# A change to a kernel

A Trainium2 kernel in raw Bass. Each change is traced through the code before it is run; then its result is given, and at the end why.

## The inputs

From the reference program:

~~~python
kernel_name = 'mk_flamingo_gated_d1_seqx_r4_60c537'
~~~

The reference program's inputs, by name, type and shape:

~~~text
x: float32 [4, 512, 256]
ctx_512: float32 [4, 512, 128]
g_xattn: float32 [1]
g_ffn: float32 [1]
L0_xattn_Wk: float32 [256, 256]
L0_xattn_bk: float32 [256]
L0_xattn_Wq: float32 [256, 256]
L0_xattn_bq: float32 [256]
L0_xattn_Wv: float32 [256, 256]
L0_xattn_bv: float32 [256]
L0_xattn_Wck: float32 [128, 256]
L0_xattn_bck: float32 [256]
L0_xattn_Wcq: float32 [256, 256]
L0_xattn_bcq: float32 [256]
L0_xattn_Wcv: float32 [128, 256]
L0_xattn_bcv: float32 [256]
L0_xattn_Wp: float32 [256, 256]
L0_xattn_bp: float32 [256]
L0_ffn_Wg: float32 [256, 8]
L0_ffn_Ws1: float32 [256, 512]
L0_ffn_Ws3: float32 [256, 512]
L0_ffn_Ws2: float32 [512, 256]
L0_ffn_We1: float32 [8, 256, 512]
L0_ffn_We3: float32 [8, 256, 512]
L0_ffn_We2: float32 [8, 512, 256]
~~~

## The kernel

This version passes the check below. Parts that the changes do not touch are left out, as marked.

~~~python
from contextlib import ExitStack
import concourse.bass as bass
import numpy as np
from concourse import mybir
F32 = mybir.dt.float32
BF16 = mybir.dt.bfloat16
I32 = mybir.dt.int32
ALU = mybir.AluOpType
ACT = mybir.ActivationFunctionType
AX = mybir.AxisListType.X
P = 128
BATCH, SEQ, DM, DC = 4, 512, 256, 128
HEADS, HD = 16, 16
EXPERTS, FF, TOPK = 8, 512, 2
KT = DM // P
QT = SEQ // P
TOK = BATCH * SEQ
NTILE = TOK // P
G = 4
SLOTS = 6
ROWS = HD * SLOTS
STACKED = ROWS + 2
SCALE = float(HD) ** -0.5
EPS = 1e-5
NEG = -1e30
RTILES = (TOK * TOPK + EXPERTS * (P - 1)) // P
XW = DM + 2
FT = FF // P
TR_BANK = (0, 1, 2)
MM_BANK, MM_RING = 4, 4
A_BANK = 0
B_BANK = 4
O_BANK, MISC_BANK = 6, 7
DOWN_BANK = 6
OUTPUTS = [("split", 0, 0), ("split", 0, 1), ("split", 1, 0), ("split", 1, 1), ("value", 0, 0), ("value", 0, 1),
           ("split", 2, 0), ("split", 2, 1), ("split", 3, 0), ("split", 3, 1), ("value", 1, 0), ("value", 1, 1)]
NSPLIT = sum(o[0] == "split" for o in OUTPUTS)
NVALUE = len(OUTPUTS) - NSPLIT
SPLIT_RING = 4
Q_PARTS = (0, 0, 0, 1, 1, 2)
K_PARTS = (0, 1, 2, 0, 1, 0)
def build(nc, x, ctx_in, w_proj, w_cross, w_out, part_bias, row_params, Wg, Ws1, Ws3, Ws2, We1, We3, We2, out):
    with ExitStack() as ctx:
        def sb(name, shape, dt=F32):
            return ctx.enter_context(nc.sbuf_tensor(name, shape, dt))
        def sem(name):
            return ctx.enter_context(nc.semaphore(name))
        stacks = nc.dram_tensor("stacks", [BATCH, 4, 3, HD, HEADS, SEQ], BF16).ap()
        maxrows = nc.dram_tensor("maxrows", [BATCH * G, 2, G * QT, 2, P], BF16).ap()
        shared_rows = nc.dram_tensor("shared_rows", [TOK, DM], F32).ap()
        routed_rows = nc.dram_tensor("routed_rows", [RTILES * P, XW], F32).ap()
        ps = ctx.enter_context(nc.psum_tensor("ps", [P, 8, 512], F32))
# ... lines 53 to 56 left out
        before = sb("before", [P, P])
# ... lines 58 to 69 left out
        V = sb("V", [P, BATCH, 2, QT, DM])
        NW = EXPERTS + 1
# ... lines 72 to 74 left out
        def cut(words):
            at[0] += words
            assert at[0] <= w_words
            return arena[:, at[0] - words:at[0]]
        stk = cut(G * 4 * G * SEQ // 2).bitcast(BF16).rearrange("p (s t h q) -> p s t h q", s=G, t=4, h=G)
        ONE_PAIR = float(np.uint32(0x3F803F80).view(np.float32))
        stk_pairs = arena[ROWS:STACKED, 0:G * 4 * G * SEQ // 2].rearrange("p (s y t w) -> p s y t w", s=G, y=2, t=2)
        def key_ones(half):
            return stk_pairs[:, 2 * half:2 * half + 2, :, 1].rearrange("p s y w -> p (s y) w")
        prob_words = cut(4 * G * SEQ)
        prob = prob_words.rearrange("p (s h q) -> p s h q", s=4, h=G)
# ... lines 86 to 92 left out
        def cut2(words):
            at2[0] += words
            assert at2[0] <= s2_words, at2[0]
            return arena2[:, at2[0] - words:at2[0]]
# ... lines 97 to 116 left out
        Y = cut2(QT * DM).rearrange("p (t c) -> p t c", t=QT)
        YT = cut2(KT * SEQ).rearrange("p (k t) -> p k t", k=KT)
# ... lines 119 to 126 left out
        yout = cut2(2 * DM).rearrange("p (r c) -> p r c", r=2)
# ... lines 128 to 130 left out
        rt = V[:, :, :, :, :].rearrange("p b y q c -> p (b y q c)")[:, NTILE * XW:]
        rat = [0]
        def rcut(words):
            rat[0] += words
            assert rat[0] <= BATCH * 2 * QT * DM - NTILE * XW
            return rt[:, rat[0] - words:rat[0]]
        NE = NTILE * EXPERTS
        def rcut3():
            return rcut(NE).rearrange("p (n e) -> p n e", n=NTILE)
# ... lines 140 to 155 left out
        NC_I = max(RTILES, NTILE, EXPERTS)
# ... lines 157 to 168 left out
        def ahead(name, n):
            return sem(name), n
# ... lines 171 to 188 left out
        STACK_DMAS = 16 * 4 * 3
# ... lines 190 to 192 left out
        a_maxed, AMAX0 = ahead("a_maxed", 2)
# ... lines 194 to 199 left out
        b_scores = sem("b_scores")
        exp_done, EXP0 = ahead("exp_done", 2)
# ... lines 202 to 218 left out
        xT_ready, XT0 = ahead("xT_ready", 1)
        up_done, UP0 = ahead("up_done", 4)
        tanh_done = sem("tanh_done")
        gated_ready = sem("gated_ready")
        hid_ready, HID0 = ahead("hid_ready", 2)
        ht_done = sem("ht_done")
        hT_ready, HT0 = ahead("hT_ready", 1)
        down_done, DOWN0 = ahead("down_done", 2)
        yout_ready, YO0 = ahead("yout_ready", 2)
        row_out = sem("row_out")
        ROW0 = 32
        pool_waited = sem("pool_waited")
        dve_waited = sem("dve_waited")
        row_added = sem("row_added")
        add_turn, ADD0 = ahead("add_turn", 2)
        assert RTILES % (BATCH - 1) == 0
        PAD_TILES = RTILES // (BATCH - 1)
        routed_tiles = routed_rows.rearrange("(t p) c -> p t c", p=P)
        x_tiles = x.rearrange("(n p) c -> p n c", p=P)
        ctx_tiles = ctx_in.rearrange("(n p) c -> p n c", p=P)
        out_tiles = out.rearrange("(n p) c -> n p c", p=P)
        block = ctx.enter_context(nc.Block())
        def key_tile(v):
            y, j = (1, v) if v < QT else (0, v - QT)
            return y, j, (0 if y else P * j)
        def a_unit(k):
            y, r = (1, k) if k < 8 else (0, k - 8)
            qt, pair = r // 2, r % 2
            return y, qt, pair, (SEQ if y else P * (qt + 1))
        JOBS = [("max", 0), ("prev", "y"), ("prev", "yt0"), ("prev", "yt1"), ("prev", "z0"), ("y", 0, 1), ("prev", "z1"),
                ("max", 1), ("y", 0, 0), ("y", 1, 1),
                ("max", 2), ("y", 1, 0), ("prev", "rt0"), ("prev", "rt1"), ("prev", "logits"), ("y", 2, 1),
                ("max", 3), ("y", 2, 0), ("y", 3, 1)]
        PREV_JOBS = [j for j in JOBS if j[0] == "prev"]
        def job(b, *what):
            if isinstance(b, int) and b == BATCH:
                return len(JOBS) * BATCH - len(PREV_JOBS) + PREV_JOBS.index(what)
            n = JOBS.index(what)
            if isinstance(b, int) and b == 0:
                return 1 + [j for j in JOBS if j not in PREV_JOBS].index(what)
            if isinstance(b, int) and b == BATCH - 1 and n > JOBS.index(("max", G - 1)):
                n -= 1
            return len(JOBS) * b + n + 1 - len(PREV_JOBS)
        @block.sync
        def _(sp):
            for b in range(BATCH):
                sp.dma_start(xall[:, 4 * b:4 * b + 4, :], x_tiles[:, 4 * b:4 * b + 4, :]).then_inc(x_in[b], 16)
                if b == 0:
                    sp.dma_start(ctx_sb, ctx_tiles).then_inc(ctx_loaded, 16)
            for r in range(SPLIT_RING):
                sp.sem_inc(parts_out[r], PARTS0)
            sp.sem_inc(mrow_out, MROW0)
            sp.sem_inc(row_out, ROW0)
            per_batch = 16 * (NSPLIT // SPLIT_RING)
            def load_stack(b, g):
                for t in range(4):
                    at_slot = 0
                    for run in (((0, 0, 0), (1, 1), (2,)) if t % 2 == 0 else ((0, 1, 2), (0, 1), (0,))):
                        dst = stk[HD * at_slot:HD * (at_slot + len(run)), g, t]
                        if len(set(run)) == 1:
                            src = stacks[b, t, run[0], :, G * g:G * g + G].rearrange("d h q -> d (h q)").unsqueeze(
                                0).to_broadcast([len(run), HD, G * SEQ])
                        else:
                            src = stacks[b, t, run[0]:run[-1] + 1, :, G * g:G * g + G].rearrange("s d h q -> (s d) (h q)")
                        sp.dma_start(dst.rearrange("p h q -> p (h q)"), src).then_inc(stack_in[g], 16)
                        at_slot += len(run)
# ... lines 285 to 299 left out
            def max_rows(u, r, g):
                sp.wait_ge(mrow_ready, u + 1)
                sp.dma_start(maxrows[u].rearrange("y c s q -> (y c) s q"), mrow[:, r]).then_inc(mrow_out, 16)
                sp.wait_ge(mrow_out, MROW0 + 16 * (u + 1))
                for y in range(2):
                    sp.dma_start(stk[ROWS:STACKED, g, 2 * y].rearrange("o h (t q) -> o (h t) q", t=QT),
                                 maxrows[u, y].rearrange("c s q -> s c q")).then_inc(max_in[g], 16)
# ... lines 307 to 321 left out
            sh = shared_rows.rearrange("(n p) c -> n p c", p=P)
            ro = routed_rows.rearrange("(n p) c -> n p c", p=P)
            sp.wait_ge(shared_in, 16)
            for t in range(4):
                sp.dma_start(xrow[:, t, 0:DM], sh[t]).then_inc(row_in[t], 16)
            sp.wait_ge(av_done, AV0 + 8 * G * BATCH)
            for t in range(NTILE):
                r = t % 4
                sp.wait_ge(yout_ready, YO0 + t + 1)
                sp.dma_start(out_tiles[t], yout[:, r % 2]).then_inc(row_out, 16)
                if t + 4 < NTILE:
                    sp.wait_ge(shared_in, 16 * ((t + 4) // QT + 1))
                    sp.dma_start(xrow[:, r, 0:DM], sh[t + 4]).then_inc(row_in[r], 16)
                else:
                    if r == 0:
                        sp.wait_ge(scattered, 16 * 2 * NTILE)
                    sp.dma_start(xrow[:, r], ro[r]).then_inc(row_in[r], 16)
                if t < EXPERTS:
                    sp.dma_start(w13[:, t, 0], We1[t].rearrange("(k p) f -> p k f", p=P)).then_inc(expert_w_in, 16)
                    sp.dma_start(w13[:, t, 1], We3[t].rearrange("(k p) f -> p k f", p=P)).then_inc(expert_w_in, 16)
                    sp.dma_start(w2[:, t], We2[t].rearrange("(k p) n -> p k n", p=P)).then_inc(expert_w_in, 16)
            with sp.Fori(0, (RTILES - 4) // 4) as i:
                for r in range(4):
                    sp.wait_ge(add_turn, ADD0 + 4 * i + r + 1)
                    sp.dma_start(xrow[:, r], ro[4 * i + r + 4]).then_inc(row_in[r], 16)
            for t in range((RTILES - 4) // 4 * 4 + 4, RTILES):
                sp.wait_ge(add_turn, ADD0 + t - 4 + 1)
                sp.dma_start(xrow[:, t % 4], ro[t]).then_inc(row_in[t % 4], 16)
            sp.wait_ge(row_out, ROW0 + 16 * NTILE)
            sp.wait_ge(dummy_out, 16)
            sp.wait_ge(row_added, 16 * RTILES)
        @block.scalar
        def _(act):
            for t in range(4):
                act.dma_start(wproj[:, t], w_proj[:, t]).then_inc(proj_in[t], 16)
                if t == 0:
                    act.dma_start(bias[:], part_bias).then_inc(bias_in, 16)
                if t == 1:
# ... lines 360 to 362 left out
            act.dma_start(wg_sb[:], Wg.rearrange("(k p) n -> p k n", p=P)).then_inc(late_in, 16)
            for s, n in ((trT_ready, TRT0), (split_high, HIGH0), (exp_done, EXP0), (o_copied, OC0), (xT_ready, XT0),
                         (hT_ready, HT0)):
                act.sem_inc(s, n)
            act.wait_ge(bias_in, 16)
            def copy_transposes(b, k):
                act.wait_ge(tr_done, TR0 + 3 * b + k + 1)
                dst = xnT[:, k] if k < 2 else ctxT
                act.copy(dst, ps[:, TR_BANK[k]]).then_inc(trT_ready, 1)
            def projections_batch(b, last):
                n = 0
                for i, (kind, t, half) in enumerate(OUTPUTS):
# ... lines 375 to 386 left out
                    act.wait_ge(split_rest, REST0 + NSPLIT * b + n - 1)
                    act.activation(q32[:, n % 2], bank, ACT.Identity,
                                   bias=bias[:, t, half:half + 1]).then_inc(split_high, 1)
                    act.wait_ge(parts_out[r], PARTS0 + 16 * (NSPLIT // SPLIT_RING * b + n // SPLIT_RING))
                    act.activation(parts[:, r, 0], bank, ACT.Identity,
                                   bias=bias[:, t, half:half + 1]).then_inc(split_high, 1)
                    n += 1
            copy_transposes(0, 0)
            copy_transposes(0, 1)
            with act.Fori(0, BATCH - 1) as b:
                projections_batch(b, False)
            projections_batch(BATCH - 1, True)
            act.wait_ge(row_params_in, 16)
            act.activation(tanh_g[:], gates_g, ACT.Tanh).then_inc(tanh_ready, 1)
            def high_rows(b, u, r, *what):
                act.wait_ge(misc_ready, MR0 + (job(b, *what) if what else 0) + 1)
                if what:
                    act.wait_ge(mrow_out, MROW0 + 16 * (u - 1))
                act.activation(mrow[:, r, 0], ps[0:32, MISC_BANK, 0:P], ACT.Copy, scale=-1.0).then_inc(mrow_high, 1)
            def exponentials(b, g, v):
                y, j, q0 = key_tile(v)
                step = 8 * (G * b + g) + v
                act.wait_ge(av_done, AV0 + step - 3)
                for h in range(G):
                    act.wait_ge(b_scores, 4 * step + h + 1)
                    act.activation(prob[:, v % 4, h, q0:SEQ], ps[:, B_BANK + h % 2, q0:SEQ], ACT.Exp,
                                   scale=SCALE).then_inc(exp_done, 1)
            def copy_o(b, g, y):
                u = G * b + g
                act.wait_ge(av_done, AV0 + 8 * u + (4 if y else 8))
                if g:
                    act.wait_ge(misc_ready, MR0 + job(b, "y", g - 1, y) + 1)
                elif not (isinstance(b, int) and b == 0):
                    act.wait_ge(misc_ready, MR0 + (job(b - 1, "y", G - 1, 1) if y else job(b, "prev", "y")) + 1)
                act.copy(osb[:, y], ps[:, O_BANK]).then_inc(o_copied, 1)
            def columns_out(b, name):
                act.wait_ge(misc_ready, MR0 + job(b, "prev", name) + 1)
                act.copy(YT[:, int(name[-1])], ps[:, MISC_BANK]).then_inc(misc_free, 1)
            def router_exp(b):
                act.wait_ge(misc_ready, MR0 + job(b, "prev", "logits") + 1)
                act.activation(expz[:, bass.ds(QT * (b - 1), QT)].rearrange("p n e -> p (n e)"),
                               ps[:, MISC_BANK, 0:QT * EXPERTS], ACT.Exp, scale=-1.0).then_inc(misc_free, 1)
            def store_rows(b):
                act.wait_ge(xr_ready, QT * b)
                act.dma_start(shared_rows.rearrange("(n p) c -> p n c", p=P)[:, bass.ds(QT * (b - 1), QT)],
                              xr[:, NTILE - QT:NTILE, 0:DM] if b is BATCH else xstage).then_inc(shared_in, 16)
            def attention_batch(b, first, last):
                for g in range(G):
                    for v in range(8):
# ... lines 436 to 450 left out
            high_rows(0, 0, 0)
            attention_batch(0, True, False)
            with act.Fori(1, BATCH - 1) as b:
                attention_batch(b, False, False)
            attention_batch(BATCH - 1, False, True)
            copy_o(BATCH - 1, G - 1, 0)
            def copy_rows(t, r):
                act.wait_ge(xt_done, t + 1)
                act.wait_ge(up_done, UP0 + 2 * t - 2)
                act.copy(xT[:, r % 2].rearrange("p k t -> p (k t)"), ps[:, 0, 0:DM]).then_inc(xT_ready, 1)
            def tanh(t, r):
                act.wait_ge(up_done, UP0 + 2 * t + 1)
                act.wait_ge(hid_ready, HID0 + t - 1)
                act.activation(th[:, r % 2], ps[:, 1 + r % 2], ACT.Tanh, scale=0.5).then_inc(tanh_done, 1)
            def copy_hidden(t, r):
                act.wait_ge(ht_done, t + 1)
                act.wait_ge(down_done, DOWN0 + t - 1)
                act.copy(hT[:, r % 2].rearrange("p f t -> p (f t)"), ps[:, 5]).then_inc(hT_ready, 1)
            def routed_out(rt, r):
                act.wait_ge(down_done, DOWN0 + NTILE + rt + 1)
                act.wait_ge(add_turn, ADD0 + rt - 1)
                act.activation(yout[:, r % 2], ps[:, DOWN_BANK, 0:DM], ACT.Copy,
                               scale=xrow[:, r, DM + 1:DM + 2]).then_inc(yout_ready, 1)
            def step(t, r, todo):
                if todo >= 3:
                    copy_rows(t + 2, r + 2)
                if todo >= 2:
                    tanh(t + 1, r + 1)
                copy_hidden(t, r)
            copy_rows(0, 0)
            copy_rows(1, 1)
            tanh(0, 0)
            for t in range(NTILE):
                step(t, t % 4, 3)
                if t == 0:
                    columns_out(BATCH, "yt0")
                    columns_out(BATCH, "yt1")
                if t == 3:
                    store_rows(BATCH)
                    columns_out(BATCH, "rt0")
                    columns_out(BATCH, "rt1")
                if t == 4:
                    router_exp(BATCH)
            act.wait_ge(row_out, ROW0 + 16 * NTILE)
            with act.Fori(0, (RTILES - 2) // 4) as i:
                for r in range(4):
                    step(NTILE + 4 * i + r, r, 3)
                    routed_out(4 * i + r, r)
            for rt in range((RTILES - 2) // 4 * 4, RTILES):
                step(NTILE + rt, rt % 4, min(3, RTILES - rt))
                routed_out(rt, rt % 4)
        @block.vector
        def _(dve):
            for s, n in ((split_rest, REST0), (split_low, LOW0), (value_ready, VAL0), (a_maxed, AMAX0),
                         (misc_free, MISC0), (hid_ready, HID0), (yout_ready, YO0)):
                dve.sem_inc(s, n)
            dve.memset(eps_c[:], EPS).then_inc(rstd_const, 1)
            dve.memset(minus_half[:], -0.5).then_inc(rstd_const, 1)
# ... lines 509 to 517 left out
            def low_part(b, n):
                r = n % SPLIT_RING
                dve.wait_ge(split_rest, REST0 + NSPLIT * b + n + 1)
                dve.wait_ge(split_mid, NSPLIT * b + n + 1)
                dve.tensor_tensor(parts[:, r, 2], rest[:, n % 2], parts[:, r, 1], ALU.subtract).then_inc(split_low, 1)
            def normalize_x(b):
                dve.wait_ge(rstd_step, 2 * b + 2)
                dve.wait_ge(tr_done, TR0 + 3 * b - 1)
                for t in range(4):
                    dve.tensor_scalar(xn[:, t], xall[:, 4 * b + t], mv[:, 4 * b + t, 0:1], rstd[:, bass.ds(4 * b + t, 1)],
                                      ALU.subtract, ALU.mult).then_inc(xn_ready, 1)
            def projections_batch(b, last):
                n = m = 0
                for i, (kind, t, half) in enumerate(OUTPUTS):
# ... lines 532 to 557 left out
            def unit_max(u, r, k):
                y, qt, pair, keys = a_unit(k)
                dve.wait_ge(a_scores, 16 * u + k + 1)
                slot = A_BANK + 2 * (k % 2)
                dve.tensor_reduce(maxes[:, r, y, 2 * pair:2 * pair + 2, qt], ps[:, slot:slot + 2, 0:keys], AX,
                                  ALU.max).then_inc(a_maxed, 1)
            def middle_rows(u, r):
                dve.wait_ge(mrow_high, u + 1)
                dve.scalar_tensor_tensor(out=mrow[:, r, 1], in0=ps[0:32, MISC_BANK, 0:P], scalar=-1.0, in1=mrow[:, r, 0],
                                         op0=ALU.mult, op1=ALU.subtract).then_inc(mrow_ready, 1)
                dve.wait_ge(mrow_ready, u + 1)
                dve.sem_inc(misc_free, 1)
            def normalize(u, y, number):
                dve.wait_ge(misc_ready, MR0 + number + 1)
                rows = ps[:, MISC_BANK].rearrange("p (q h c) -> p q h c", q=QT, h=G)
                done = 2 * u + (1 if y else 2)
                dve.reciprocal(recip[:, y], rows[:, :, :, HD]).then_inc(recip_done, 1)
                dve.wait_ge(recip_done, done)
                dve.wait_ge(y_added, YA0 + u)
                dve.tensor_tensor(ynorm[:, y], rows[:, :, :, 0:HD],
                                  recip[:, y].unsqueeze(3).to_broadcast([P, QT, G, HD]), ALU.mult).then_inc(ynorm_ready, 1)
                dve.wait_ge(ynorm_ready, done)
                dve.sem_inc(misc_free, 1)
            def residual(b, half):
                dve.wait_ge(misc_ready, MR0 + job(b, "prev", f"z{half}") + 1)
                dve.wait_ge(xb_ready, b)
                tiles = xall[:, bass.ds(QT * (b - 1) + 2 * half, 2)]
                dve.scalar_tensor_tensor(out=tiles, in0=ps[:, MISC_BANK].rearrange("p (t c) -> p t c", t=2),
                                         scalar=tanh_g[:, 0:1], in1=tiles, op0=ALU.mult, op1=ALU.add).then_inc(misc_free, 1)
            def second_stats(b):
                dve.wait_ge(misc_free, MISC0 + job(b, "prev", "z1") + 1)
                dve.sem_inc(dve_waited, 1)
                for t in range(QT):
                    dve.bn_stats(stats[:, t], xall[:, QT * (b - 1) + t]).then_inc(stats2_done, 1)
                for t in range(QT):
                    dve.wait_ge(stats2_done, QT * (b - 1) + t + 1)
                    dve.sem_inc(dve_waited, 1)
                    dve.bn_aggr(mv[:, t], stats[:, t]).then_inc(aggr2_done, 1)
            def second_rows(b, half):
                dve.wait_ge(v_staged, G * b)
                dve.wait_ge(rstd2_step, 2 * b)
                for t in range(2 * half, 2 * half + 2):
                    n = QT * (b - 1) + t
                    dve.tensor_scalar(xr[:, n, 0:DM] if b is BATCH else xstage[:, t], xall[:, n], mv[:, t, 0:1],
                                      rstd[:, t:t + 1], ALU.subtract, ALU.mult).then_inc(xr_ready, 1)
            def attention_batch(b, first, last):
                for g in range(G):
                    for v in range(8):
# ... lines 606 to 633 left out
            def chain(ins):
                steps_done[0] += 1
                ins.then_inc(route_step, 1)
                dve.wait_ge(route_step, steps_done[0])
            def over_e(t):
                return t.unsqueeze(2).to_broadcast([P, NTILE, EXPERTS])
# ... lines 640 to 664 left out
            def assign_slots():
# ... lines 666 to 673 left out
                chain(dve.tensor_tensor_scan(ends, ones_e, ntiles, 0.0, ALU.mult, ALU.add))
                chain(dve.tensor_tensor(passed, tile_no.unsqueeze(2).to_broadcast([P, RTILES, EXPERTS]),
                                        ends.unsqueeze(1).to_broadcast([P, RTILES, EXPERTS]), ALU.is_ge))
                chain(dve.tensor_reduce(emap_f, passed, AX, ALU.add))
                dve.tensor_scalar(emap, emap_f, float(EXPERTS - 1), None, ALU.min).then_inc(emap_ready, 1)
# ... lines 679 to 688 left out
            def hidden(t, r):
                a, b_ = ps[:, 1 + r % 2], ps[:, 3 + r % 2]
                dve.wait_ge(tanh_done, t + 1)
                dve.scalar_tensor_tensor(out=gated[:, r % 2], in0=th[:, r % 2], scalar=1.0, in1=a, op0=ALU.add,
                                         op1=ALU.mult).then_inc(gated_ready, 1)
                dve.wait_ge(gated_ready, t + 1)
                dve.wait_ge(up_done, UP0 + 2 * t + 2)
                dve.tensor_tensor(hid[:, r % 2], gated[:, r % 2], b_, ALU.mult).then_inc(hid_ready, 1)
            def shared_out(t, r):
                dve.wait_ge(down_done, DOWN0 + t + 1)
                dve.wait_ge(row_out, ROW0 + 16 * (t - 1))
                dve.scalar_tensor_tensor(out=yout[:, r % 2], in0=ps[:, DOWN_BANK, 0:DM], scalar=ffn_c[:, 0:1],
                                         in1=xall[:, t], op0=ALU.mult, op1=ALU.add).then_inc(yout_ready, 1)
            hidden(0, 0)
            for t in range(NTILE):
                hidden(t + 1, t + 1)
                if t == 1:
                    residual(BATCH, 0)
                shared_out(t, t)
                if t == 1:
# ... lines 709 to 715 left out
                if t == 5:
                    assign_slots()
            with dve.Fori(0, (RTILES - 2) // 4) as i:
                for r in range(4):
                    hidden(NTILE + 4 * i + r + 1, r + 1)
            for rt in range((RTILES - 2) // 4 * 4 + 1, RTILES):
                hidden(NTILE + rt, rt % 4)
        @block.gpsimd
        def _(pool):
# ... lines 725 to 743 left out
            def alone():
                pool.sem_inc(pool_waited, 1)
            for c in range(BATCH):
                pool.wait_ge(aggr_done, 4 * (c + 1))
# ... lines 748 to 771 left out
            def add_types(b, g):
                u = G * b + g
                pool.wait_ge(ynorm_ready, 2 * u + 2)
                if g == 0 and not (isinstance(b, int) and b == 0):
                    pool.wait_ge(misc_ready, MR0 + job(b, "prev", "yt1") + 1)
                cols = Y[:, :, G * HD * g:G * HD * (g + 1)].rearrange("p q (h d) -> p q h d", h=G)
                pool.tensor_tensor(cols, ynorm[:, 0], ynorm[:, 1], ALU.add).then_inc(y_added, 1)
            def second_rstd(b):
                pool.wait_ge(aggr2_done, QT * b)
                alone()
                r_b = rstd[:, 0:QT]
                pool.tensor_tensor(r_b, mv[:, 0:QT, 1], eps_c[:].to_broadcast([P, QT]),
                                   ALU.add).then_inc(rstd2_step, 1)
                pool.wait_ge(rstd2_step, 2 * b - 1)
                alone()
                pool.tensor_tensor(r_b, r_b, minus_half[:].to_broadcast([P, QT]), ALU.pow).then_inc(rstd2_step, 1)
            def attention_batch(b, first):
                for g in range(G):
# ... lines 790 to 801 left out
                    for v in range(4, 8):
                        _y, j, q0 = key_tile(v)
                        pool.wait_ge(exp_done, EXP0 + 4 * (8 * u + v) + 4)
                        alone()
                        diag = prob[:, v % 4, :, q0:q0 + P]
# ... lines 807 to 823 left out
            pool.tensor_scalar(steps, consts_i[:, 0:NTILE], float(P), None, ALU.mult).then_inc(row_tail, 1)
            pool.tensor_scalar(tile_no, consts_i[:, 0:RTILES], 1.0, None, ALU.mult).then_inc(row_tail, 1)
            pool.memset(ones_e, 1.0).then_inc(row_tail, 1)
            pool.memset(restart, 1.0).then_inc(row_tail, 1)
# ... lines 828 to 835 left out
            for k in range(2):
                pool.wait_ge(slots_ready, k + 1)
                if k:
                    pool.wait_ge(scattered, 16 * NTILE)
                pool.tensor_copy(xr[:, :, DM + 1], wts[:, k]).then_inc(row_tail, 1)
                pool.wait_ge(row_tail, 7 + k)
                for n in range(NTILE):
                    pool.indirect_dma_start(out=routed_rows[:, :], out_offset=bass.IndirectOffsetOnAxis(
                        ap=slot_i[:, k, n:n + 1].bitcast(mybir.dt.uint32), axis=0), in_=xr[:, n, :], in_offset=None).then_inc(scattered, 16)
            pool.wait_ge(row_out, ROW0 + 16 * NTILE)
            pool.wait_ge(dummy_out, 16)
            def add_rows(rt, r):
                pool.wait_ge(yout_ready, YO0 + NTILE + rt + 1)
                alone()
                pool.indirect_dma_start(out=out[:, :], out_offset=bass.IndirectOffsetOnAxis(
                    ap=xrow[:, r, DM:DM + 1].bitcast(mybir.dt.uint32), axis=0), in_=yout[:, r % 2], in_offset=None,
                    compute_op=ALU.add).then_inc(row_added, 16)
                pool.wait_ge(row_added, 16 * (rt + 1))
                pool.sem_inc(add_turn, 1)
            with pool.Fori(0, RTILES // 4) as i:
                for r in range(4):
                    add_rows(4 * i + r, r)
            for rt in range(RTILES // 4 * 4, RTILES):
                add_rows(rt, rt % 4)
        @block.tensor
        def _(pe):
            for s, n in ((tr_done, TR0), (mm_done, MM0), (misc_ready, MR0), (av_done, AV0),
                         (up_done, UP0), (down_done, DOWN0)):
                pe.sem_inc(s, n)
            pe.wait_ge(consts_ready, 11)
            def to_columns(b, k):
                pe.wait_ge(trT_ready, TRT0 + 3 * b + k - 2)
                src = xn if k < 2 else ctx_b
                for t in range(QT):
                    mm = pe.transpose(ps[:, TR_BANK[k], P * t:P * t + P], src[:, t, P * (k % 2):P * (k % 2) + P], ident[:])
                mm.then_inc(tr_done, 1)
            WEIGHT_ORDER = [("split", 0), ("split", 1), ("split", 2), ("value", 0), ("split", 3)]
            SPLITS = [i for i, o in enumerate(OUTPUTS) if o[0] == "split"]
            VALUES = [i for i, o in enumerate(OUTPUTS) if o[0] == "value"]
            def x_to_columns(b):
                pe.wait_ge(xn_ready, 4 * b + 4)
                to_columns(b, 0)
                to_columns(b, 1)
            def projections_batch(b, last):
                for i, (kind, t, half) in enumerate(OUTPUTS):
                    if i == 4:
# ... lines 882 to 902 left out
                    else:
                        for s in range(2):
                            tok = slice(P * (2 * half + s), P * (2 * half + s) + P)
                            dst = bank[:, DM * s:DM * s + DM]
                            if t == 0:
                                for k in range(KT):
                                    mm = pe.matmul(dst, xnT[:, k, tok], wproj[:, 3, k], start=k == 0, stop=k == KT - 1)
                            else:
                                mm = pe.matmul(dst, ctxT[:, tok], wcross[:, 1], start=True, stop=True)
                    mm.then_inc(mm_done, 1)
            x_to_columns(0)
            with pe.Fori(0, BATCH - 1) as b:
                projections_batch(b, False)
            projections_batch(BATCH - 1, True)
            pe.wait_ge(late_in, 32)
            def score_unit(u, b, g, k):
                y, qt, pair, keys = a_unit(k)
                pe.wait_ge(a_maxed, AMAX0 + 16 * u + k - 1)
                slot = A_BANK + 2 * (k % 2)
                for s in range(2):
                    h = 2 * pair + s
                    mm = pe.matmul(ps[:, slot + s, 0:keys], stk[0:ROWS, g, 2 * y, h, P * qt:P * qt + P],
                                   stk[0:ROWS, g, 2 * y + 1, h, 0:keys], start=True, stop=bool(y))
                    if not y:
                        mm = pe.matmul(ps[:, slot + s, keys - P:keys], ident_b[:], causal_b[:], start=False, stop=True)
                mm.then_inc(a_scores, 1)
            def key_scores(b, g, v, heads):
                y, j, q0 = key_tile(v)
                for h in heads:
                    pe.wait_ge(exp_done, EXP0 + 4 * (8 * (G * b + g) + v) + h - 1)
                    pe.matmul(ps[:, B_BANK + h % 2, q0:SEQ], stk[0:STACKED, g, 2 * y + 1, h, P * j:P * j + P],
                              stk[0:STACKED, g, 2 * y, h, q0:SEQ], start=True, stop=True).then_inc(b_scores, 1)
            def times_values(b, g, v):
                y, j, q0 = key_tile(v)
                u = G * b + g
                if v == 0:
                    pe.wait_ge(v_staged, u + 1)
                if j == 0:
                    pe.wait_ge(o_copied, OC0 + 2 * u + (0 if y else 1))
                pe.wait_ge(exp_done, EXP0 + 4 * (8 * u + v) + 4)
                if not y:
                    pe.wait_ge(masked, 4 * u + j + 1)
                for h in range(G):
                    mm = pe.matmul(ps[32 * h:32 * h + 32, O_BANK, q0:SEQ], vaug[:, g % 2, v, h], prob[:, v % 4, h, q0:SEQ],
                                   start=j == 0, stop=j == QT - 1)
                mm.then_inc(av_done, 1)
            def max_to_rows(u, r, wait_job):
                pe.wait_ge(a_maxed, AMAX0 + 16 * u + 16)
                pe.wait_ge(misc_free, MISC0 + wait_job)
                pe.transpose(ps[0:32, MISC_BANK, 0:P], maxes[:, r].rearrange("p y h q -> p (y h q)"),
                             ident[:]).then_inc(misc_ready, 1)
            def o_to_rows(u, y, number):
                pe.wait_ge(o_copied, OC0 + 2 * u + (1 if y else 2))
                pe.wait_ge(misc_free, MISC0 + number)
                for t in range(QT):
                    mm = pe.transpose(ps[:, MISC_BANK, P * t:P * t + P], osb[:, y, P * t:P * t + P], ident[:])
                mm.then_inc(misc_ready, 1)
            def y_to_columns(b, k):
                pe.wait_ge(y_added, YA0 + G * b)
                pe.wait_ge(misc_free, MISC0 + job(b, "prev", f"yt{k}"))
                for t in range(QT):
                    mm = pe.transpose(ps[:, MISC_BANK, P * t:P * t + P], Y[:, t, P * k:P * k + P], ident[:])
                mm.then_inc(misc_ready, 1)
            def project_out(b, half):
                pe.wait_ge(misc_free, MISC0 + job(b, "prev", f"z{half}"))
                for t in range(2):
                    tok = slice(P * (2 * half + t), P * (2 * half + t) + P)
                    for k in range(KT):
                        mm = pe.matmul(ps[:, MISC_BANK, DM * t:DM * t + DM], YT[:, k, tok], wp_sb[:, k],
                                       start=k == 0, stop=k == KT - 1)
                mm.then_inc(misc_ready, 1)
            def normed_to_columns(b, k):
                pe.wait_ge(xr_ready, QT * b)
                pe.wait_ge(misc_free, MISC0 + job(b, "prev", f"rt{k}"))
                for t in range(QT):
                    rows = (xr[:, NTILE - QT + t] if b is BATCH else xstage[:, t])[:, P * k:P * k + P]
                    mm = pe.transpose(ps[:, MISC_BANK, P * t:P * t + P], rows, ident[:])
                mm.then_inc(misc_ready, 1)
            def router(b):
                pe.wait_ge(misc_free, MISC0 + job(b, "prev", "logits"))
                for t in range(QT):
                    for k in range(KT):
                        mm = pe.matmul(ps[:, MISC_BANK, EXPERTS * t:EXPERTS * t + EXPERTS], YT[:, k, P * t:P * t + P],
                                       wg_sb[:, k], start=k == 0, stop=k == KT - 1)
                mm.then_inc(misc_ready, 1)
            def attention_batch(b, first, last):
                for g in range(G):
                    ahead_g, ahead_b = (g + 2) % G, b + (g + 2) // G
                    pe.wait_ge(stack_in[g], STACK_DMAS * (b + 1))
                    pe.wait_ge(max_in[g], 32 * (b + 1))
                    if not (last and g >= 2):
                        pe.wait_ge(stack_in[ahead_g], STACK_DMAS * (ahead_b + 1))
                    for v in range(8):
                        key_scores(b, g, v, (0, 1))
                        if v >= 2:
                            times_values(b, g, v - 2)
                        elif g > 0:
                            times_values(b, g - 1, 6 + v)
                        elif not first:
                            times_values(b - 1, G - 1, 6 + v)
                        key_scores(b, g, v, (2, 3))
                        if not (last and g >= 2):
                            score_unit(G * b + g + 2, ahead_b, ahead_g, 2 * v)
                            score_unit(G * b + g + 2, ahead_b, ahead_g, 2 * v + 1)
                        if v == 1 and not (last and g == G - 1):
                            max_to_rows(G * b + g + 1, (g + 1) % 2, job(b, "max", g))
                        if v == 2 and g > 0:
                            o_to_rows(G * b + g - 1, 0, job(b, "y", g - 1, 0))
                        elif v == 2 and not first:
                            o_to_rows(G * b - 1, 0, job(b, "prev", "y"))
                        if v == 6:
                            o_to_rows(G * b + g, 1, job(b, "y", g, 1))
                        if not first and g == 0:
                            if v in (3, 4):
                                y_to_columns(b, v - 3)
                            if v in (5, 7):
                                project_out(b, (v - 5) // 2)
                        if not first and g == 2:
                            if v in (3, 4):
                                normed_to_columns(b, v - 3)
# ... lines 1023 to 1025 left out
            for u in range(2):
                pe.wait_ge(stack_in[u], STACK_DMAS)
                for k in range(16):
                    score_unit(u, 0, u, k)
                if u == 0:
                    max_to_rows(0, 0, 0)
# ... lines 1032 to 1037 left out
            o_to_rows(G * BATCH - 1, 0, job(BATCH, "prev", "y"))
            def rows_to_columns(t, r, turn):
                pe.wait_ge(row_in[r], 16 * turn)
                pe.wait_ge(xT_ready, XT0 + t)
                for k in range(KT):
                    mm = pe.transpose(ps[:, 0, P * k:P * k + P], xrow[:, r, P * k:P * k + P], ident[:])
                mm.then_inc(xt_done, 1)
            def up(t, r, e, turn_hidden=None):
                pe.wait_ge(xT_ready, XT0 + t + 1)
                pe.wait_ge(hid_ready, HID0 + t - 1)
                for m in range(2):
                    if m and turn_hidden:
                        turn_hidden()
                    for k in range(KT):
                        mm = pe.matmul(ps[:, 1 + 2 * m + r % 2], xT[:, r % 2, k], w13[:, e, m, k], start=k == 0, stop=k == KT - 1)
                    mm.then_inc(up_done, 1)
            def hidden_to_columns(t, r):
                pe.wait_ge(hid_ready, HID0 + t + 1)
                pe.wait_ge(hT_ready, HT0 + t)
                for f in range(FT):
                    mm = pe.transpose(ps[:, 5, P * f:P * f + P], hid[:, r % 2, P * f:P * f + P], ident[:])
                mm.then_inc(ht_done, 1)
            def down(t, r, e):
                pe.wait_ge(hT_ready, HT0 + t + 1)
                pe.wait_ge(yout_ready, YO0 + t)
                for f in range(FT):
                    mm = pe.matmul(ps[:, DOWN_BANK, 0:DM], hT[:, r % 2, f], w2[:, e, f], start=f == 0, stop=f == FT - 1)
                mm.then_inc(down_done, 1)
            pe.wait_ge(shared_w_in, 16 * 3)
            rows_to_columns(0, 0, 1)
            rows_to_columns(1, 1, 1)
            up(0, 0, EXPERTS)
            for t in range(NTILE):
                rows_to_columns(t + 2, (t + 2) % 4, (t + 2) // 4 + 1)
                if t + 1 < NTILE:
                    up(t + 1, t + 1, EXPERTS, lambda: hidden_to_columns(t, t))
                else:
                    pe.wait_ge(emap_ready, 1)
                    pe.wait_ge(expert_w_in, 16 * 3 * EXPERTS)
                    first = pe.value_load(emap[0:1, 0:1], min_val=0, max_val=EXPERTS - 1)
                    up(t + 1, t + 1, first, lambda: hidden_to_columns(t, t))
                if t == 0:
                    y_to_columns(BATCH, 0)
                if t == 1:
                    project_out(BATCH, 0)
                if t == 3:
                    normed_to_columns(BATCH, 0)
                if t == 4:
                    router(BATCH)
                down(t, t, EXPERTS)
                if t == 0:
# ... lines 1089 to 1093 left out
                if t == 5:
                    pe.wait_ge(chosen_ready, 1)
                    flat = chosen_b.rearrange("p e n -> p (e n)")
                    pe.matmul(ps[:, MISC_BANK, 0:NE], before_b[:], flat, start=True, stop=True)
                    pe.matmul(ps[:, MISC_BANK, NE:2 * NE], ones_b[:], flat, start=True, stop=True).then_inc(counts_done, 1)
            turns = NTILE // 4
            def expert(rt):
                return pe.value_load(emap[0:1, bass.ds(rt, 1)], min_val=0, max_val=EXPERTS - 1)
            with pe.Fori(0, (RTILES - 2) // 4) as i:
                this = expert(4 * i)
                for r in range(4):
                    rt = 4 * i + r
                    after = expert(rt + 1)
                    rows_to_columns(NTILE + rt + 2, (r + 2) % 4, turns + i + 1 + (r + 2) // 4)
                    up(NTILE + rt + 1, r + 1, after, lambda: hidden_to_columns(NTILE + rt, r))
                    down(NTILE + rt, r, this)
                    this = after
            for rt in range((RTILES - 2) // 4 * 4, RTILES):
                if rt + 2 < RTILES:
                    rows_to_columns(NTILE + rt + 2, (rt + 2) % 4, turns + (rt + 2) // 4 + 1)
                if rt + 1 < RTILES:
                    up(NTILE + rt + 1, rt + 1, expert(rt + 1), lambda: hidden_to_columns(NTILE + rt, rt))
                else:
                    hidden_to_columns(NTILE + rt, rt)
                down(NTILE + rt, rt, expert(rt))
def _layout(inputs):
    import numpy as np
    a = {name: np.asarray(v) for name, v in inputs.items()}
    def attn(name):
        return a["L0_xattn_" + name]
    def by_dim(w):
        return w.reshape(w.shape[:-1] + (HEADS, HD)).swapaxes(-1, -2).reshape(w.shape)
    def rows(w):
        return w.reshape(-1, P, w.shape[-1]).transpose(1, 0, 2)
    arrays = {
        "x": a["x"].reshape(TOK, DM),
        "ctx": a["ctx_512"].reshape(TOK, DC),
        "w_proj": np.stack([rows(by_dim(attn("Wq"))), rows(by_dim(attn("Wk"))), rows(by_dim(attn("Wcq"))),
                            rows(attn("Wv"))], 1),
        "w_cross": np.stack([by_dim(attn("Wck")), attn("Wcv")], 1),
        "w_out": rows(attn("Wp")),
        "part_bias": np.stack([by_dim(attn(n)).reshape(KT, P).T for n in ("bq", "bk", "bcq", "bck")], 1),
        "row_params": np.concatenate([attn("bv"), attn("bcv"), attn("bp"), a["g_xattn"], a["g_ffn"]]),
    }
    for name in ("Wg", "Ws1", "Ws3", "Ws2", "We1", "We3", "We2"):
        arrays[name] = a["L0_ffn_" + name]
    return {name: np.ascontiguousarray(v) for name, v in arrays.items()}
def kernel(**inputs):
    import numpy as np
# ... lines 1143 to 1146 left out
    for name, a in _layout(inputs).items():
        arrays[f"in_{name}"] = a
        args.append(nc.dram_tensor(f"in_{name}", a.shape, mybir.dt.from_np(a.dtype), kind="ExternalInput").ap())
    args.append(nc.dram_tensor("out_0", (TOK + P, DM), F32, kind="ExternalOutput").ap())
# ... lines 1151 to 1154 left out
~~~

## The check

Each version is built for the chip and then run in the instruction-level simulator with its race detector on. The run must end, and the outputs must be finite and agree with the reference within bounds. A version can fail by a data race, a semaphore race, a deadlock, NaN or inf, wrong values, a read of memory that it has not written, or a refusal by the build. The simulator fills memory that was never written with NaN and refuses most reads of bytes that still belong to an earlier tile.

## Change 1, to the kernel above

~~~diff
--- before.py
+++ after.py
@@ -241,6 +241,10 @@
         def key_tile(v):
             y, j = (1, v) if v < QT else (0, v - QT)
             return y, j, (0 if y else P * j)
+        def b_bank(b, g, h):
+            if isinstance(b, int) and b == BATCH - 1 and g >= 2:
+                return (B_BANK + h if h < 2 else A_BANK + h - 2), 4
+            return B_BANK + h % 2, 2
         def a_unit(k):
             y, r = (1, k) if k < 8 else (0, k - 8)
             qt, pair = r // 2, r % 2
@@ -409,7 +413,7 @@
                 act.wait_ge(av_done, AV0 + step - 3)
                 for h in range(G):
                     act.wait_ge(b_scores, 4 * step + h + 1)
-                    act.activation(prob[:, v % 4, h, q0:SEQ], ps[:, B_BANK + h % 2, q0:SEQ], ACT.Exp,
+                    act.activation(prob[:, v % 4, h, q0:SEQ], ps[:, b_bank(b, g, h)[0], q0:SEQ], ACT.Exp,
                                    scale=SCALE).then_inc(exp_done, 1)
             def copy_o(b, g, y):
                 u = G * b + g
@@ -472,11 +476,11 @@
                 act.activation(yout[:, r % 2], ps[:, DOWN_BANK, 0:DM], ACT.Copy,
                                scale=xrow[:, r, DM + 1:DM + 2]).then_inc(yout_ready, 1)
             def step(t, r, todo):
-                if todo >= 3:
-                    copy_rows(t + 2, r + 2)
                 if todo >= 2:
                     tanh(t + 1, r + 1)
                 copy_hidden(t, r)
+                if todo >= 3:
+                    copy_rows(t + 2, r + 2)
             copy_rows(0, 0)
             copy_rows(1, 1)
             tanh(0, 0)
@@ -926,12 +930,12 @@
                     if not y:
                         mm = pe.matmul(ps[:, slot + s, keys - P:keys], ident_b[:], causal_b[:], start=False, stop=True)
                 mm.then_inc(a_scores, 1)
-            def key_scores(b, g, v, heads):
+            def key_scores(b, g, v, h):
                 y, j, q0 = key_tile(v)
-                for h in heads:
-                    pe.wait_ge(exp_done, EXP0 + 4 * (8 * (G * b + g) + v) + h - 1)
-                    pe.matmul(ps[:, B_BANK + h % 2, q0:SEQ], stk[0:STACKED, g, 2 * y + 1, h, P * j:P * j + P],
-                              stk[0:STACKED, g, 2 * y, h, q0:SEQ], start=True, stop=True).then_inc(b_scores, 1)
+                bank, ring = b_bank(b, g, h)
+                pe.wait_ge(exp_done, EXP0 + 4 * (8 * (G * b + g) + v) + h + 1 - ring)
+                pe.matmul(ps[:, bank, q0:SEQ], stk[0:STACKED, g, 2 * y + 1, h, P * j:P * j + P],
+                          stk[0:STACKED, g, 2 * y, h, q0:SEQ], start=True, stop=True).then_inc(b_scores, 1)
             def times_values(b, g, v):
                 y, j, q0 = key_tile(v)
                 u = G * b + g
@@ -992,18 +996,23 @@
                     pe.wait_ge(max_in[g], 32 * (b + 1))
                     if not (last and g >= 2):
                         pe.wait_ge(stack_in[ahead_g], STACK_DMAS * (ahead_b + 1))
+                    else:
+                        pe.wait_ge(a_maxed, AMAX0 + 16 * G * BATCH)
                     for v in range(8):
-                        key_scores(b, g, v, (0, 1))
+                        key_scores(b, g, v, 0)
+                        if not (last and g >= 2):
+                            score_unit(G * b + g + 2, ahead_b, ahead_g, 2 * v)
+                        key_scores(b, g, v, 1)
                         if v >= 2:
                             times_values(b, g, v - 2)
                         elif g > 0:
                             times_values(b, g - 1, 6 + v)
                         elif not first:
                             times_values(b - 1, G - 1, 6 + v)
-                        key_scores(b, g, v, (2, 3))
+                        key_scores(b, g, v, 2)
                         if not (last and g >= 2):
-                            score_unit(G * b + g + 2, ahead_b, ahead_g, 2 * v)
                             score_unit(G * b + g + 2, ahead_b, ahead_g, 2 * v + 1)
+                        key_scores(b, g, v, 3)
                         if v == 1 and not (last and g == G - 1):
                             max_to_rows(G * b + g + 1, (g + 1) % 2, job(b, "max", g))
                         if v == 2 and g > 0:
@@ -1068,7 +1077,6 @@
             rows_to_columns(1, 1, 1)
             up(0, 0, EXPERTS)
             for t in range(NTILE):
-                rows_to_columns(t + 2, (t + 2) % 4, (t + 2) // 4 + 1)
                 if t + 1 < NTILE:
                     up(t + 1, t + 1, EXPERTS, lambda: hidden_to_columns(t, t))
                 else:
@@ -1076,6 +1084,7 @@
                     pe.wait_ge(expert_w_in, 16 * 3 * EXPERTS)
                     first = pe.value_load(emap[0:1, 0:1], min_val=0, max_val=EXPERTS - 1)
                     up(t + 1, t + 1, first, lambda: hidden_to_columns(t, t))
+                rows_to_columns(t + 2, (t + 2) % 4, (t + 2) // 4 + 1)
                 if t == 0:
                     y_to_columns(BATCH, 0)
                 if t == 1:
@@ -1104,17 +1113,17 @@
                 for r in range(4):
                     rt = 4 * i + r
                     after = expert(rt + 1)
+                    up(NTILE + rt + 1, r + 1, after, lambda: hidden_to_columns(NTILE + rt, r))
                     rows_to_columns(NTILE + rt + 2, (r + 2) % 4, turns + i + 1 + (r + 2) // 4)
-                    up(NTILE + rt + 1, r + 1, after, lambda: hidden_to_columns(NTILE + rt, r))
                     down(NTILE + rt, r, this)
                     this = after
             for rt in range((RTILES - 2) // 4 * 4, RTILES):
-                if rt + 2 < RTILES:
-                    rows_to_columns(NTILE + rt + 2, (rt + 2) % 4, turns + (rt + 2) // 4 + 1)
                 if rt + 1 < RTILES:
                     up(NTILE + rt + 1, rt + 1, expert(rt + 1), lambda: hidden_to_columns(NTILE + rt, rt))
                 else:
                     hidden_to_columns(NTILE + rt, rt)
+                if rt + 2 < RTILES:
+                    rows_to_columns(NTILE + rt + 2, (rt + 2) % 4, turns + (rt + 2) // 4 + 1)
                 down(NTILE + rt, rt, expert(rt))
 def _layout(inputs):
     import numpy as np
~~~

### Trace

**Step 1. The hunks in order.**
- `b_bank(b, g, h)` is new. For batch 3 with g >= 2, heads 0..3 go to banks 4, 5, 0, 1 with ring 4. Otherwise it is `B_BANK + h % 2` (4, 5) with ring 2.
- `exponentials` on ScalarE reads `ps[:, b_bank(b, g, h)[0]]`.
- ScalarE `step`: `copy_rows(t + 2)` moves behind `tanh` and `copy_hidden`. It touches bank 0, xT, xt_done, up_done and xT_ready.
- `key_scores` takes one head. Its exp_done wait becomes `+ h + 1 - ring`, and its bank comes from `b_bank`.
- PE attention: units 2v and 2v+1 are spread between the heads. A new wait on `AMAX0 + 16 * G * BATCH` covers the last two groups.
- PE feed-forward, three places: `rows_to_columns(t + 2)` moves behind `up(t + 1)`.

**Step 2. The expert reorder: is there a cycle between PE and ScalarE?**
PE at t runs `up(t+1)`, with `hidden_to_columns(t)` inside, then rows(t+2), then down(t). `up(t+1)` needs `XT0 + t + 2`, so copy_rows(t+1), which now ends ScalarE step t-1.

For t=0, copy_rows(1) and tanh(0) stand before the loop. PE issues the first half of up(1), which frees tanh(1). `hidden_to_columns(0)` needs hidden(0), hence tanh(0) and up(0). Then ht_done frees copy_hidden(0). rows(2) waits `XT0 + 2`, met by copy_rows(1), and then copy_rows(2) gets xt_done 3.

The middle trip t=7 has the same chain: copy_rows(8) comes from step 6, rows(9) follows up(8), and copy_rows(9) closes step 7. No edge points forward. At t=0, `columns_out` still comes after all of step 0, and on PE `y_to_columns(BATCH, 0)` still follows rows(2).

**Step 3. The tail of the experts.**
RTILES = (4096 + 1016) // 128 = 39. The Fori covers 9 * 4 = 36 tiles, and 36, 37, 38 remain. At rt=36, `rt + 2 < RTILES` gives rows 38, and ScalarE has todo = 3. At 37 todo is 2 and at 38 it is 1, with no rows and no copy on either engine. The counts agree.

The row load for rt+2 needs add_turn from add rt-2, which needs routed_out(rt-2). That is issued in an earlier ScalarE step, so no cycle arises there. The lambdas are called inside the same iteration, so late binding changes nothing.

**Step 4. Reuse of xT and bank 0.**
`copy_rows(t+2)` waits `UP0 + 2 * t + 2`, which means up(t) has finished reading that xT half. `rows_to_columns(t+2)` waits `XT0 + t + 2`, so copy_rows(t+1) has read bank 0 before the transpose overwrites it. Moving either later weakens neither wait.

**Step 5. Banks 0 and 1 as score banks: can a DVE maximum still be reading them?**
In batch 3, units 14 and 15 are scored during g=0 and g=1, so 256 maxima exist in all. The new `pe.wait_ge(a_maxed, AMAX0 + 16 * G * BATCH)` at g=2 waits for all 256. No score unit follows it. This entry is closed.

At the exit, `rows_to_columns(0)` overwrites bank 0. Before it stands `o_to_rows(G * BATCH - 1, 0, ...)`, which waits `OC0 + 2 * 15 + 2`. That is the last `copy_o`, which itself waits `AV0 + 128`, and every `times_values` waits on its exponentials. Closed as well.

**Step 6. The ring inside the new regime.**
Number a score n = 4 * step + h, with exponentials counted the same way. The wait is `EXP0 + n + 1 - ring`, which means exponentials 0..n-ring are complete. With ring 2 that is through n-2, the previous user of bank 4 + h % 2. With ring 4 it is through n-4, the same head one step earlier, which is the previous user once two steps have used four banks. At v=1 of g=2 (step 113, h=0, n=452) the previous user of bank 4 is 448 = n-4. That is right.

**Step 7. The first step of the new regime: who used banks 4 and 5 last?**
The switch is at batch 3, g=2, v=0: step = 8 * 14 = 112. Its h=0 has n = 448 and bank 4. The step before, 111 (g=1, v=7), still used ring 2: h=0 and h=2 in bank 4, h=1 and h=3 in bank 5. The last user of bank 4 is therefore n = 446, that is n-2 and not n-4.

The wait now reads `EXP0 + 4 * 112 + 0 + 1 - 4`, which is EXP0 + 445, so exponentials 0..444 are known complete. Exponential 446 need not be. The old wait, `+ h - 1`, demanded EXP0 + 447, which covers 446.

For h=1, n = 449 and bank 5: the wait is EXP0 + 446, covering 0..445, while the last user is 447.

**Step 8. Does another wait on PE supply the missing order?**
Key score 447 in step 111 waited `EXP0 + 4 * 111 + 3 + 1 - 2` = EXP0 + 446, so 445 is the newest exponential PE has observed.

After it at v=7, g=1, the printed branches add nothing: `max_to_rows` is at v=1, `o_to_rows` at v=2 and v=6, and `project_out` only at g=0. At the top of g=2 come `stack_in[2]` and `max_in[2]`. The latter concerns the rows of unit 14, transposed at g=1, v=1.

The a_maxed wait concerns DVE. Its last unit, scored at v=7 of g=1, was issued before key score 447, and `unit_max` waits only on a_scores. The DVE loop around it is left out, but nothing printed has DVE wait on exp_done.

Between h=0 and h=1 at g=2, v=0, no score unit remains. `times_values(b, 1, 6)` comes only after h=1, and it waits on step 110. The masks of unit 13, v=7 are needed only at g=2, v=1. So neither write is ordered after its reader.

**Step 9. What the overlap means.**
Exponential 446 reads `ps[:, 4, 384:512]` (v=7, j=3, q0=384). Key score 448 has y=1 and q0=0, so it writes `ps[:, 4, 0:512]`, all 128 partitions, same bytes. The pair in bank 5 (447 and 449) is the same.

The Trainium skill's PSUM page says that a TensorE write and a ScalarE read of one bank and quadrant must be separated by a semaphore, because the hardware does not arbitrate. In practice the a_maxed wait may last long enough for the short exponentials to finish. That is timing and not an order, and a race detector judges order.

**Step 10. Remaining places.**
The interleaved score units keep `AMAX0 + 16 * u + k - 1`, so slots 0..1 and 2..3 alternate as before, in the same sequence of k. ScalarE's wait `4 * step + h + 1` still matches one increment per head. Dropping the h=2 and h=3 ring to four banks is sound at the switch, since their banks 0 and 1 are covered by step 5.

**Step 11. Weighing.**
The reorder of the experts closes, and so does the handover of banks 0 and 1. The handover of banks 4 and 5 from ring 2 to ring 4 does not: the wait at scores 448 and 449 is two exponentials short. The expected first failure is an unordered PE write against a ScalarE read of bank 4, reported as a data race. Wrong values would come only if the timing were also unlucky.

Verdict before the run: it fails with a data race (chance of passing: 6 in 100).

### Result

The version failed with a data race.

~~~text
PsumBankConflict: PSUM bank conflict (core 0): PE WRITE(ps) and the earlier Activation READ(ps) both use PSUM bank 4, partitions 0-31, and nothing orders them: the earlier instruction is Activation instruction #589 and engine PE is only synchronized with Activation instructions through #588.
Prior Instruction I-2199 : ACT Activation wait:S[b_scores]>=447 out=[dt.float32@arena_set+23936:[[27648, 128], [1, 128]]] in=[dt.float32@ps_set+2432:[[4096, 128], [1, 128]], 0, 0.25, 0] func=ActivationFunctionType.Exp  update:S[exp_done]++1
Current Instruction I-8086 :  PE Matmult wait:S[exp_done]>=447 out=[dt.float32@ps_set+2048:[[4096, 128], [1, 512]]] in=[dt.bfloat16@arena_set+20480:[[55296, 98], [1, 512]], dt.bfloat16@arena_set+22528:[[55296, 98], [1, 128]]] start_tensor_calc=True stop_tensor_calc=True tile_size=(128, 128) tile_position=(0, 0)  update:S[b_scores]++1
~~~

## Trying a fix

Step 7 found this fault. The PE write is score 448: its `exp_done>=447` is 448 + 1 - 4 plus EXP0 of 2. The earlier ACT read, `b_scores>=447`, is exponential 446, #589, at PSUM offset 2432, bank 4 column 384; PE reaches only #588. Heads 0 and 1 there need ring 2.

~~~diff
--- before.py
+++ after.py
@@ -934,4 +934,6 @@
                 y, j, q0 = key_tile(v)
                 bank, ring = b_bank(b, g, h)
+                if g == 2 and v == 0 and h < 2:
+                    ring = 2
                 pe.wait_ge(exp_done, EXP0 + 4 * (8 * (G * b + g) + v) + h + 1 - ring)
                 pe.matmul(ps[:, bank, q0:SEQ], stk[0:STACKED, g, 2 * y + 1, h, P * j:P * j + P],
~~~

Scores 448 and 449 now wait for exponentials 446 and 447, the last readers of banks 4 and 5. Scores 450 and 451 enter banks 0 and 1 behind the a_maxed wait, and from 452 on ring 4 names the true previous user. The two stronger waits need only exponentials whose scores and `av_done` counts are already issued, so no cycle appears. Remaining risk: the reordered expert part, which the first fault may have hidden; its printed waits close. Chance of passing: 91 in 100.

The patched version passed the check.

The run confirms that ring 2 for heads 0 and 1 at g=2, v=0 supplies the missing order, and that the reordered feed-forward hid no second fault the check finds; the patched version was not run on a chip. The patch cures the fault: it gives up only the illegal lead of two scores, while heads 2 and 3 and all later steps keep ring 4. The printed code shows no other place to mend.

## Why change 1 failed

For heads 0 and 1, ring 4 is a valid distance only once a step with four banks has gone before; at the switch, the last reader of banks 4 and 5 is still two scores back. The earlier kernel's `+ h - 1` demanded that at every step.

The rule comes from the Trainium skill's PSUM page: a TensorE write and a ScalarE read of one bank and quadrant need a semaphore. On a chip an overlap raises `PSUM_COLLISION` and spoils the read. Whether the timing would overlap is not run.

The trace in hindsight. The trace's forecast was right, and by the right cause. Steps 7 and 8 decided it, and both hold: the one picked the switch, the other showed that no later wait on PE makes up for it.

The result settles that the a_maxed wait gives no order with the exponentials. Step 8 leaned partly on the left-out DVE loop, and the message now covers that. The pair in bank 5, scores 449 and 447, has the same shortfall by the count, but no run showed it alone; the patched version covers it too. The trace named no second fault, and the passing run shows none.

To carry over. When a ring of PSUM banks is widened partway through a loop, check the first trip after the switch, bank by bank: the write must be ordered after the bank's actual last reader before the switch, by the ring's own wait or by another one, as the a_maxed wait does for banks 0 and 1. The new ring length alone does not name that reader.
